# A change to a kernel

A Trainium2 kernel in raw Bass. Each change is traced through the code before it is run; then its result is given, and at the end why.

## The inputs

From the reference program:

~~~python
kernel_name = 'mk_flamingo_gated_d1_seqx_r4_92af99'
~~~

The reference program's inputs, by name, type and shape:

~~~text
x: float32 [4, 512, 512]
ctx_2048: float32 [4, 512, 512]
g_xattn: float32 [1]
g_ffn: float32 [1]
L0_xattn_Wq: float32 [512, 512]
L0_xattn_bq: float32 [512]
L0_xattn_Wk: float32 [512, 512]
L0_xattn_bk: float32 [512]
L0_xattn_Wv: float32 [512, 512]
L0_xattn_bv: float32 [512]
L0_xattn_Wo: float32 [512, 512]
L0_xattn_bo: float32 [512]
L0_ffn_weight: float32 [512, 512]
L0_ffn_scale_weight: float32 [512]
L0_ffn_bias: float32 [512]
~~~

## The kernel

This version passes the check below. Parts that the changes do not touch are left out, as marked.

~~~python
from contextlib import ExitStack
import concourse.bass as bass
from concourse import mybir
F32 = mybir.dt.float32
F32R = mybir.dt.float32r
ALU = mybir.AluOpType
ACT = mybir.ActivationFunctionType
AXIS_X = mybir.AxisListType.X
P = 128
B, S, D = 4, 512, 512
H, HD = 16, 32
KC = D // P
QH = P // HD
TILES = 2
TOK = TILES * P
CHUNKS = B * S // TOK
PER_B = S // TOK
OCT = 8
OCTS = P // OCT
PAIRS = OCT // 2
HT = H * TILES
BANK = 512
GROUPS = QH
GT = TOK // GROUPS
ROUNDS_A_BANK = BANK // (2 * GROUPS * H)
POOL_OCTS = 6
ACT_TOKENS = OCT // 2
EPS = 1e-5
HI, LO = 0, 1
DMA = 16
MOVES = GROUPS * QH
WARM = (12,)
def reached(engine, semaphore, value):
    if not (isinstance(value, int) and value <= 0):
        engine.wait_ge(semaphore, value)
def gated_attention_kernel(nc, x, ctx_t, g_attn, g_ffn, wq_t, bq, wk_t, bk, wv_t, bv, wo_t, bo,
                           wf_t, scale, bf, v_scratch, out):
    stack = ExitStack()
    with stack:
        def sb(name, shape, dt=F32):
            return stack.enter_context(nc.sbuf_tensor(name, shape, dt))
        def psum(name, banks=1):
            return stack.enter_context(nc.psum_tensor(name, [P, banks * BANK], F32))
        def sem(name):
            return stack.enter_context(nc.semaphore(name))
        weights = {n: sb(f"{n}_parts", [P, 2, KC, D], F32R) for n in ("wv", "wq", "wk", "wo", "wf")}
        ident = sb("ident", [P, P])
        same_token = sb("same_token", [P, OCT])
        bq_col, bk_col = sb("bq_col", [P, KC]), sb("bk_col", [P, KC])
        bv_row, bo_row, bf_row = sb("bv_row", [P, D]), sb("bo_row", [P, D]), sb("bf_row", [P, D])
        scale_row = sb("scale_row", [P, D])
        gates = sb("gates", [P, 2])
        tanh_g = sb("tanh_g", [P, 2])
        minus_half = sb("minus_half", [P, TILES])
# ... lines 55 to 59 left out
        rstd = [sb(f"rstd{i}", [P, TILES]) for i in (1, 2)]
        ctx_raw = sb("ctx_raw", [P, KC, TOK])
        ctx_parts = sb("ctx_parts", [P, 2, KC, TOK], F32R)
        xa_parts = sb("xa_parts", [P, 2, KC, TOK], F32R)
        x2_parts = sb("x2_parts", [P, 2, KC, TOK], F32R)
        q_t, k_t = sb("q_t", [P, GROUPS, KC, GT]), sb("k_t", [P, GROUPS, KC, GT])
        v_or_norm = sb("v_or_norm", [P, TILES, D])
        v_rows = x2_norm = v_or_norm
        q_pad = sb("q_pad", [P, GROUPS, QH, KC, GT])
        k_rows = sb("k_rows", [P, QH, KC, GT])
        k_keys = sb("k_keys", [P, GT, H])
        v_keys = sb("v_keys", [P, TILES * OCTS, HD])
        turned = sb("turned", [P, OCTS, 2, 2, H])
        peak = sb("peak", [P, OCTS, 2])
        probs = sb("probs", [P, OCTS, 2, H])
        total = sb("total", [P, OCTS, 2])
        inv_total = sb("inv_total", [P, OCTS, 2])
        probs_t = sb("probs_t", [P, OCTS, HT])
        spread = sb("spread", [P, OCTS, HT, OCT])
        late = sb("late", [P, 2, TOK * KC])
        x2_spare = sb("x2_spare", [P, TILES, D])
        wf_raw = sb("wf_raw", [P, KC, D // 2])
        attn_t = late[:, 0].rearrange("p (k n) -> p k n", k=KC)
        x2 = late[:, 1].rearrange("p (t n) -> p t n", t=TILES)
        spread_flat = spread[:].rearrange("p o h t -> p (o h t)").rearrange("p (s w) -> p s w", s=2)
        w_raw = [w.rearrange("p (k n) -> p k n", k=KC) for w in (
            spread_flat[:, 0], spread_flat[:, 1], late[:].rearrange("p a n -> p (a n)"))]
        acc = [psum(f"acc{i}") for i in range(2)]
        turn_ps = [psum(f"turn_ps{i}") for i in range(2)]
        score_ps = [psum(f"score_ps{i}") for i in range(2)]
        attn_ps = psum("attn_ps", 2)
        last_tile = ((acc[1], slice(0, D // 2)), (attn_ps, slice(D // 2, D)))
        biases_in, bv_in, consts_in = sem("biases_in"), sem("bv_in"), sem("consts_in")
        gates_in, scale_in = sem("gates_in"), sem("scale_in")
        x_in, res_in, ctx_in = sem("x_in"), sem("res_in"), sem("ctx_in")
        q_moved, k_moved, k_laid = sem("q_moved"), sem("k_moved"), sem("k_laid")
        q_saved = sem("q_saved")
        k_saved = sem("k_saved")
        v_saved, v_in = sem("v_saved"), sem("v_in")
        y_saved = [sem(f"y_saved{t}") for t in range(TILES)]
        y_spare_saved = sem("y_spare_saved")
        sp_passed, dve_passed = sem("sp_passed"), sem("dve_passed")
        zeroed, consts_made, gates_done, rows_scaled = (
            sem("zeroed"), sem("consts_made"), sem("gates_done"), sem("rows_scaled"))
        w_scaled, w_hi, w_lo = sem("w_scaled"), sem("w_hi"), sem("w_lo")
        v_mm, q_mm, k_mm, o_mm, f_mm = (sem(n) for n in ("v_mm", "q_mm", "k_mm", "o_mm", "f_mm"))
        score_mm, attn_mm, x1_turned, x2_turned = (
            sem(n) for n in ("score_mm", "attn_mm", "x1_turned", "x2_turned"))
        v_out, q_out, k_out, o_out, f_out, a_out = (
            sem(n) for n in ("v_out", "q_out", "k_out", "o_out", "f_out", "a_out"))
        x1_hi, x1_lo, x2_hi, x2_lo, ctx_hi, ctx_lo, at_hi, at_lo = (
            sem(n) for n in ("x1_hi", "x1_lo", "x2_hi", "x2_lo", "ctx_hi", "ctx_lo", "at_hi", "at_lo"))
        s_turned, s_peak, s_sub, s_exp, s_total, s_inv, s_probs, s_back = (
            sem(n) for n in ("s_turned", "s_peak", "s_sub", "s_exp", "s_total", "s_inv", "s_probs", "s_back"))
        spread_dve, spread_pool, spread_act = sem("spread_dve"), sem("spread_pool"), sem("spread_act")
# ... lines 115 to 119 left out
        n_done = [sem(f"n{i}_done") for i in (1, 2)]
        res_biased, x2_biased = sem("res_biased"), sem("x2_biased")
        q_scratch = nc.dram_tensor("q_scratch", (P, KC * TOK), F32, kind="Internal").ap()
        k_scratch = nc.dram_tensor("k_scratch", (P, KC * TOK), F32, kind="Internal").ap()
        x_rows = x.rearrange("b s d -> (b s) d")
        out_rows = out.rearrange("b s d -> (b s) d")
        def tiles_of(rows, c):
            return rows[bass.ds(c * TOK, TOK), :].rearrange("(t p) n -> p t n", p=P)
        def by_rows(w):
            return w.rearrange("(k p) n -> p k n", p=P)
        W_ORDER = [("wk", wk_t, 0, (0, P, D // 2)), ("wv", wv_t, 2, (0, D // 2)), ("wq", wq_t, 1, (0, D // 2)),
                   ("wo", wo_t, 0, (0, D // 2)), ("wf", wf_t, 3, (0, D // 2))]
        WK, WV, WQ, WO, WF = range(len(W_ORDER))
        def piece(w, n, j):
            starts = (*W_ORDER[n][3], D)
            return w[:, :, starts[j]:starts[j + 1]]
        def attn_rows(t, q):
            return attn_t[HD * q:HD * (q + 1), :, GT * t:GT * (t + 1)].rearrange("p m (o e) -> p m o e", e=OCT)
        def attn_block(t, q):
            return attn_ps[HD * t:HD * (t + 1), :].rearrange("p (o q m e) -> p q m o e", q=QH, m=KC, e=OCT)[:, q]
        def raw_piece(n, j):
            if n == WF:
                return (x2_spare[:].rearrange("p t (k n) -> p (t k) n", k=KC // TILES), wf_raw[:])[j]
            return piece(w_raw[W_ORDER[n][2]], n, j)
        def pieces_to(n, j):
            return sum(len(W_ORDER[m][3]) for m in range(n)) + j + 1
        w_in = {(n, j): sem(f"{w[0]}_in{j}") for n, w in enumerate(W_ORDER) for j in range(len(w[3]))}
        block = stack.enter_context(nc.Block())
        def steps(engine, step, ahead=2):
            step(0)
            step(1)
            with engine.Fori(2, CHUNKS - ahead) as i:
                step(i)
            for i in range(CHUNKS - ahead, CHUNKS + 1):
                step(i)
        def exists(c):
            return not isinstance(c, int) or 0 <= c < CHUNKS
        def first(c):
            return isinstance(c, int) and c == 0
        def final(c):
            return isinstance(c, int) and c == CHUNKS - 1
        def late_f(c):
            return isinstance(c, int) and c == CHUNKS - 3
        def at_parts(c):
            return x2_parts if first(c) else xa_parts
        def shared_spread(c):
            return first(c) or final(c)
        def x2_of(c):
            return x2_spare if isinstance(c, int) and c == CHUNKS - 2 else x2
        def f_banks(c, t):
            if final(c) and t == TILES - 1:
                return last_tile
            if isinstance(c, int) and c >= CHUNKS - 3:
                return ((score_ps[t], slice(0, D)),)
            return ((acc[t], slice(0, D)),)
        def groups_of(c, tile, engine):
            each = GROUPS // TILES
            if not final(c):
                return range(tile * each, (tile + 1) * each) if engine == "act" else ()
            return (tile * each + (0 if engine == "act" else 1),)
        @block.sync
        def _(sp):
            def load_x(c):
                reached(sp, x1_turned, TILES * c)
                sp.sem_inc(sp_passed, 1)
                sp.dma_start(x_norm[:], tiles_of(x_rows, c)).then_inc(x_in, DMA)
            def load_res(c):
                reached(sp, o_out, TILES * c)
                sp.sem_inc(sp_passed, 1)
                sp.dma_start(x_res[:], tiles_of(x_rows, c)).then_inc(res_in, DMA)
            def load_ctx(c):
                reached(sp, ctx_lo, c)
                sp.sem_inc(sp_passed, 1)
                sp.dma_start(ctx_raw[:], ctx_t[:, bass.ds(c * TOK, TOK)].rearrange(
                    "(k p) n -> p k n", p=P)).then_inc(ctx_in, DMA)
            def save_q(c):
                sp.wait_ge(q_out, KC * (c + 1))
                reached(sp, q_moved, DMA * GROUPS * c)
                sp.sem_inc(sp_passed, 1)
                sp.dma_start(q_scratch[:], q_t[:].rearrange("p t m n -> p (t m n)")).then_inc(q_saved, DMA)
            def load_q(c):
                sp.wait_ge(q_saved, DMA * (c + 1))
                sp.sem_inc(sp_passed, 1)
                reached(sp, score_mm, 2 * c)
                for t in range(GROUPS):
                    sp.dma_start(q_pad[HD * t:HD * (t + 1), t].rearrange("p q m n -> p q (m n)"),
                                 q_scratch[:].rearrange("(q d) (t x) -> t d q x", q=QH, t=GROUPS)[t]
                                 ).then_inc(q_moved, DMA)
            def save_k(c):
                sp.wait_ge(k_out, KC * (c + 1))
                reached(sp, k_moved, DMA * GROUPS * c)
                sp.sem_inc(sp_passed, 1)
                sp.dma_start(k_scratch[:], k_t[:].rearrange("p t m n -> p (t m n)")).then_inc(k_saved, DMA)
            def load_k(c):
                sp.wait_ge(k_saved, DMA * (c + 1))
                sp.sem_inc(sp_passed, 1)
                reached(sp, k_laid, c)
                for t in range(GROUPS):
                    sp.dma_start(k_rows[HD * t:HD * (t + 1)].rearrange("p q m n -> p q (m n)"),
                                 k_scratch[:].rearrange("(q d) (t x) -> t d q x", q=QH, t=GROUPS)[t]
                                 ).then_inc(k_moved, DMA)
            def save_v(c):
                sp.wait_ge(v_out, TILES * (c + 1))
                sp.sem_inc(sp_passed, 1)
                sp.dma_start(tiles_of(v_scratch, c), v_rows[:]).then_inc(v_saved, DMA)
            def load_v(c):
                sp.wait_ge(v_saved, DMA * (c + 1))
                reached(sp, attn_mm, 2 * c)
                sp.sem_inc(sp_passed, 1)
                sp.dma_start(v_keys[:], v_scratch[bass.ds(c * TOK, TOK), :].rearrange(
                    "(o t) (g d) -> (t g) o d", t=OCT, d=HD)).then_inc(v_in, DMA)
            def save_y(c, tiles=range(TILES)):
                for t in tiles:
                    for n, (_, cols) in enumerate(f_banks(c, t)):
                        sp.wait_ge(f_out, TILES * c + t + n + 1)
                        sp.sem_inc(sp_passed, 1)
                        sp.dma_start(out_rows[bass.ds(c * TOK + P * t, P), cols], x2_of(c)[:, t, cols]
                                     ).then_inc(y_saved[t] if x2_of(c) is x2 else y_spare_saved, DMA)
            def load_w(n, j):
                _, w, slot, _ = W_ORDER[n]
                for m in range(n):
                    if W_ORDER[m][2] == slot:
                        sp.wait_ge(w_lo, pieces_to(m, len(W_ORDER[m][3]) - 1))
                sp.dma_start(raw_piece(n, j), piece(by_rows(w), n, j)).then_inc(w_in[n, j], DMA)
# ... lines 244 to 282 left out
            def sync_step(i):
# ... lines 284 to 300 left out
                if exists(i - 1) and not late_f(i - 1):
                    save_y(i - 1)
                if exists(i + 1):
                    load_v(i + 1)
                if exists(i + 3):
                    load_x(i + 3)
            steps(sp, sync_step, ahead=3)
            sp.wait_ge(v_saved, DMA * CHUNKS)
            for t in range(TILES):
                sp.wait_ge(y_saved[t], DMA * (CHUNKS - 1 + (len(last_tile) - 1 if t == TILES - 1 else 0)))
            sp.wait_ge(y_spare_saved, DMA * TILES)
        @block.tensor
        def _(pe):
            def bank_free(user, c, b):
                if user in ("v", "o", "f"):
                    pe.wait_ge({"v": v_out, "o": o_out, "f": f_out}[user], TILES * c + b + 1)
                elif user:
                    pe.wait_ge({"q": q_out, "k": k_out}[user], KC * c + 2 * (b + 1))
            def product(dst, left, right, low_ready=None, right_low_ready=None, right_low_last=False):
                mixed = ((LO, HI), (HI, LO)) if right_low_last else ((HI, LO), (LO, HI))
# ... lines 321 to 327 left out
                return last
            def rows_layer(parts, w, done, high_ready, low_ready=None, banks=lambda t: ((acc[t], slice(0, D)),),
                           tiles=range(TILES), w_low_ready=None):
                for t in tiles:
                    high_ready(t)
                    for n, (bank, cols) in enumerate(banks(t)):
                        product(bank[:, cols], lambda a, k: parts[:, a, k, P * t:P * (t + 1)],
                                lambda b, k: weights[w][:, b, k, cols],
                                (lambda: low_ready(t)) if low_ready and n == 0 else None,
                                w_low_ready if t == 0 else None, bool(w_low_ready)).then_inc(done, 1)
            def cols_layer(w, parts, done, prev, prev_c, w_new=None, low_ready=None, blocks=range(2)):
                for b in blocks:
                    bank_free(prev, prev_c, b)
                    for m in (2 * b, 2 * b + 1):
# ... lines 342 to 345 left out
                            def w_low_ready(ready=ready):
                                pe.wait_ge(w_lo, ready)
                        last = product(acc[b][:, TOK * (m % 2):TOK * (m % 2 + 1)],
                                       lambda a, k: weights[w][:, a, k, P * m:P * (m + 1)],
                                       lambda c, k: parts[:, c, k, :],
                                       w_low_ready, low_ready if m == 0 else None)
                    last.then_inc(done, 1)
            def turn(src, done, t):
                for k in range(KC):
                    last = pe.transpose(turn_ps[t][:, P * k:P * (k + 1)], src[:, t, P * k:P * (k + 1)], ident[:])
                last.then_inc(done, 1)
            def turn_x1(c, prev):
                for t in range(TILES):
                    pe.wait_ge(n_done[0], TILES * c + t + 1)
                    prev(t)
                    turn(x_norm, x1_turned, t)
            def turn_x2(c, prev, tiles=range(TILES)):
                for t in tiles:
                    pe.wait_ge(n_done[1], TILES * c + t + 1)
                    prev(t)
                    turn(x2_norm, x2_turned, t)
            def x1_read(c):
                return lambda t: pe.wait_ge(x1_lo, TILES * c + t + 1)
            def x2_read(c):
                return lambda t: pe.wait_ge(x2_lo, TILES * c + t + 1)
            def v_layer(c, prev="q", t_done=None):
                def high_ready(t):
                    if t_done and t == 1:
                        t_done()
                    bank_free(prev, c, t)
                    if first(c) and t == 0:
                        pe.wait_ge(w_hi, pieces_to(WV, 1))
                rows_layer(ctx_parts, "wv", v_mm, high_ready,
                           w_low_ready=(lambda: pe.wait_ge(w_lo, pieces_to(WV, 1))) if first(c) else None)
            def q_layer(c, prev="k", prev_c=None, w_new=None, blocks=range(2)):
                if 0 in blocks:
                    pe.wait_ge(x1_lo, TILES * (c + 1))
                cols_layer("wq", xa_parts, q_mm, prev, c if prev_c is None else prev_c, w_new, blocks=blocks)
            def k_layer(c, prev, prev_c, blocks=range(2)):
                if first(c):
                    pe.wait_ge(ctx_hi, c + 1)
                    cols_layer("wk", ctx_parts, k_mm, prev, prev_c, WK, lambda: pe.wait_ge(ctx_lo, c + 1))
                else:
                    pe.wait_ge(ctx_lo, c + 1)
                    cols_layer("wk", ctx_parts, k_mm, prev, prev_c, blocks=blocks)
            def o_layer(c, prev, prev_c):
                def high_ready(t):
                    pe.wait_ge(at_hi, TILES * c + t + 1)
                    bank_free(prev, prev_c, t)
                rows_layer(at_parts(c), "wo", o_mm, high_ready, lambda t: pe.wait_ge(at_lo, TILES * c + t + 1))
            def f_layer(c, prev, prev_c):
                def high_ready(t):
                    pe.wait_ge(x2_hi, TILES * c + t + 1)
                    bank_free(prev, prev_c, t)
                rows_layer(x2_parts, "wf", f_mm, high_ready, lambda t: pe.wait_ge(x2_lo, TILES * c + t + 1))
            def late_f_tile(c, t, within=None):
                def high_ready(t):
                    pe.wait_ge(x2_hi, TILES * c + t + 1)
                    if late_f(c):
                        pe.wait_ge(s_turned, TILES * (CHUNKS - 1) + t + 1)
                    elif final(c) and t == TILES - 1:
                        pe.wait_ge(o_out, TILES * CHUNKS)
                        pe.wait_ge(at_hi, TILES * CHUNKS)
                    else:
                        pe.wait_ge(f_out, TILES * (c - 1) + t + 1)
                def low_ready(t):
                    if within:
                        within()
                    pe.wait_ge(x2_lo, TILES * c + t + 1)
                rows_layer(x2_parts, "wf", f_mm, high_ready, low_ready, lambda t: f_banks(c, t), (t,))
            def score(c):
                pe.wait_ge(q_moved, DMA * GROUPS * (c + 1))
                pe.wait_ge(k_laid, c + 1)
                for b in range(2):
                    reached(pe, s_turned, 2 * c if isinstance(c, int) and c == 0 else 2 * c - 1 + b)
                    for o in range(ROUNDS_A_BANK):
                        for pair in range(PAIRS):
                            n = PAIRS * (ROUNDS_A_BANK * b + o) + pair
                            last = pe.matmul(
                                score_ps[b][HD * pair:HD * (pair + 1), P * o:P * (o + 1)],
                                k_keys[:, 2 * n:2 * n + 2].rearrange("p s g -> p (s g)"),
                                q_pad[:].rearrange("p t q m (n s) -> p (t q m) n s", s=2)[:, :, n],
                                start=True, stop=True)
                    last.then_inc(score_mm, 1)
            def attend(c):
                pe.wait_ge(v_in, DMA * (c + 1))
                reached(pe, a_out, MOVES * c)
                for b, spread_done in enumerate((spread_dve, spread_pool)):
                    if shared_spread(c) and b == 0:
                        pe.wait_ge(spread_dve, c + 1)
                        pe.wait_ge(spread_act, 1 if first(c) else 2)
                    elif not shared_spread(c):
                        pe.wait_ge(spread_done, c + 1 if b == 0 else c)
                    for o in range(ROUNDS_A_BANK):
                        for t in range(GROUPS):
                            eight = ROUNDS_A_BANK * b + o
                            last = pe.matmul(
                                attn_ps[HD * t:HD * (t + 1), P * eight:P * (eight + 1)],
                                v_keys[:, GT // OCT * t + eight, :],
                                spread[:, GROUPS // TILES * eight + t // TILES, H * (t % TILES):H * (t % TILES + 1), :],
                                start=True, stop=True)
                    last.then_inc(attn_mm, 1)
            def keep_clock(count):
                for _ in range(count):
                    pe.matmul(score_ps[0][:, :P], ident[:], ident[:], start=True, stop=True)
            pe.wait_ge(consts_made, 1)
            keep_clock(WARM[0])
            k_layer(0, None, 0)
# ... lines 454 to 492 left out
            def last_tensor_step(i):
                late_f_tile(i - 2, 0, lambda: turn_x2(i - 2, x2_read(i - 3), (1,)))
                o_layer(i - 1, "o", i - 2)
                late_f_tile(i - 2, 1, lambda: turn_x2(i - 1, x2_read(i - 2), (0,)))
                late_f_tile(i - 1, 0, lambda: turn_x2(i - 1, x2_read(i - 2), (1,)))
                late_f_tile(i - 1, 1)
            steps(pe, tensor_step)
        @block.scalar
        def _(act):
            def high(dst, src):
                return nc.scalar.activation(dst, src, ACT.Identity)
            def turned_hi(parts, ready, done, c, free, tiles=range(TILES)):
                for t in tiles:
                    act.wait_ge(ready, TILES * c + t + 1)
                    free(t)
                    high(parts[:, HI, :, P * t:P * (t + 1)],
                         turn_ps[t][:].rearrange("p (k n) -> p k n", k=KC)).then_inc(done, 1)
            def x1_high(c):
                def free(t):
                    if exists(c - 2) and not first(c - 2):
                        act.wait_ge(o_mm, TILES * (c - 1))
                    else:
                        reached(act, q_mm, 2 * c)
                turned_hi(xa_parts, x1_turned, x1_hi, c, free)
            def x2_high(c, tiles=range(TILES)):
                def free(t):
                    reached(act, f_mm, TILES * (c - 1) + t + 1 if isinstance(c, int) and c > 0 else TILES * c)
                turned_hi(x2_parts, x2_turned, x2_hi, c, free, tiles)
            def ctx_high(c):
                act.wait_ge(ctx_in, DMA * (c + 1))
                reached(act, v_mm, 2 * c)
                high(ctx_parts[:, HI], ctx_raw[:]).then_inc(ctx_hi, 1)
            def exp(c):
                act.wait_ge(s_sub, c + 1)
                nc.scalar.activation(probs[:], probs[:], ACT.Exp).then_inc(s_exp, 1)
            def spread_some(c):
                act.wait_ge(s_back, c + 1)
                reached(act, attn_mm, 2 * c)
                if first(c):
                    act.wait_ge(w_lo, pieces_to(WO, 1))
                    act.wait_ge(consts_made, 2)
                for e in range(ACT_TOKENS):
                    last = nc.scalar.activation(spread[:, :, :, e], probs_t[:], ACT.Identity,
                                                scale=same_token[:, e:e + 1])
                last.then_inc(spread_act, 1)
            def cols_bias(c, dst, bias, ready, taken, each, done, blocks):
                if 0 in blocks:
# ... lines 540 to 547 left out
            def q_bias(c, blocks=range(2)):
                cols_bias(c, q_t, bq_col, q_mm, q_saved, DMA, q_out, blocks)
            def k_bias(c, blocks=range(2)):
                cols_bias(c, k_t, bk_col, k_mm, k_saved, DMA, k_out, blocks)
            def lay_keys(c):
                act.wait_ge(k_moved, DMA * GROUPS * (c + 1))
                reached(act, score_mm, 2 * c)
                nc.scalar.activation(k_keys[:].rearrange("p n (m q) -> p n m q", q=QH),
                                     k_rows[:].rearrange("p q m n -> p n m q"), ACT.Identity).then_inc(k_laid, 1)
# ... lines 557 to 565 left out
            def attn_high(c, tile):
                if tile == 0 and not first(c):
                    act.wait_ge(q_mm, 2 * (c + 2) if exists(c + 1) else 2 * CHUNKS)
                if final(c):
                    act.wait_ge(a_out, MOVES * c + QH * (tile + 1))
                    act.wait_ge(a_out_dve, QH * (tile + 1))
                else:
                    act.wait_ge(a_out, MOVES * c + MOVES // TILES * (tile + 1))
                high(at_parts(c)[:, HI, :, P * tile:P * (tile + 1)],
                     attn_t[:, :, P * tile:P * (tile + 1)]).then_inc(at_hi, 1)
            def w_high(n, j):
                name = W_ORDER[n][0]
                if n == WF:
                    act.wait_ge(w_scaled, j + 1)
                else:
                    act.wait_ge(w_in[n, j], DMA)
                high(piece(weights[name][:, HI], n, j), raw_piece(n, j)).then_inc(w_hi, 1)
# ... lines 583 to 646 left out
        def _(dve):
            def low(dst, src, hi):
                return nc.vector.tensor_tensor(dst, src, hi.bitcast(F32), ALU.subtract)
            def turned_lo(parts, hi_done, done, c, tiles=range(TILES)):
                for t in tiles:
                    dve.wait_ge(hi_done, TILES * c + t + 1)
                    n = slice(P * t, P * (t + 1))
                    low(parts[:, LO, :, n], turn_ps[t][:].rearrange("p (k n) -> p k n", k=KC),
                        parts[:, HI, :, n]).then_inc(done, 1)
            def row_stats(which, src, c, t):
                if which == 0 and t == 0:
                    dve.wait_ge(x_in, DMA * (c + 1))
                if which == 1:
                    dve.wait_ge(o_out, TILES * c + t + 1)
                nc.vector.bn_stats(stats[which][:, t, :], src[:, t, :]).then_inc(n_stats[which], 1)
            def variance(which, c, tiles):
# ... lines 663 to 669 left out
                nc.vector.tensor_scalar(var_eps[which][:, t], moments[which][:, t, 1], EPS, None,
                                        ALU.add).then_inc(n_eps[which], len(tiles))
            def norm_stats(which, src, c, tiles=(0, 1)):
                for t in tiles:
                    row_stats(which, src, c, t)
                variance(which, c, tiles)
            def norm_apply(which, src, dst, c, tiles=(0, 1)):
                dve.wait_ge(n_rstd[which], TILES * c + tiles[-1] + 1)
                for t in tiles:
                    nc.vector.tensor_scalar(dst[:, t, :], src[:, t, :], moments[which][:, t, 0:1],
                                            rstd[which][:, t:t + 1], ALU.subtract, ALU.mult
                                            ).then_inc(n_done[which], 1)
            def second_stats(c, t):
                norm_stats(1, x2_of(c), c, (t,))
            def second_apply(c, t):
                if t == 0:
                    dve.wait_ge(v_saved, DMA * (c + 2 if exists(c + 1) else CHUNKS))
                norm_apply(1, x2_of(c), x2_norm, c, (t,))
            def scale_w(j):
                dve.wait_ge(w_in[WF, j], DMA)
                raw = raw_piece(WF, j)
                nc.vector.tensor_tensor(raw, raw, scale_row[:, D // 2 * j:D // 2 * (j + 1)].unsqueeze(1)
                                        .broadcast_to([P, KC, D // 2]), ALU.mult).then_inc(w_scaled, 1)
            def w_low(n, j):
                name = W_ORDER[n][0]
                dve.wait_ge(w_hi, pieces_to(n, j))
                low(piece(weights[name][:, LO], n, j), raw_piece(n, j),
                    piece(weights[name][:, HI], n, j)).then_inc(w_lo, 1)
            def v_bias(c, t):
                dve.wait_ge(v_mm, TILES * c + t + 1)
                if exists(c - 2):
                    dve.wait_ge(x2_turned, TILES * (c - 1))
                else:
                    reached(dve, v_saved, DMA * c)
                nc.vector.tensor_tensor(v_rows[:, t, :], acc[t][:], bv_row[:], ALU.add).then_inc(v_out, 1)
            def scores_turn(c):
                flat = turned[:].rearrange("p o a b g -> p (o a b g)")
                for b in range(2):
                    dve.wait_ge(score_mm, 2 * c + b + 1)
                    nc.vector.transpose(
                        flat[:, BANK * b:BANK * (b + 1)].rearrange("p (e s x) -> p e s x", s=2, x=HT),
                        score_ps[b][:].rearrange("p (e x s) -> p e s x", x=HT, s=2)).then_inc(s_turned, 1)
            def own(token):
                return turned[:, :, token, token, :]
            def softmax_a(c):
                dve.wait_ge(s_turned, 2 * (c + 1))
                for s in range(2):
                    nc.vector.tensor_reduce(peak[:, :, s], own(s), AXIS_X, ALU.max).then_inc(s_peak, 1)
                for s in range(2):
                    dve.wait_ge(s_peak, 2 * c + s + 1)
                    last = nc.vector.tensor_tensor(probs[:, :, s, :], own(s),
                                                   peak[:, :, s].unsqueeze(2).broadcast_to([P, OCTS, H]),
                                                   ALU.subtract)
                last.then_inc(s_sub, 1)
            def softmax_b(c):
                dve.wait_ge(s_exp, c + 1)
                nc.vector.tensor_reduce(total[:], probs[:], AXIS_X, ALU.add).then_inc(s_total, 1)
                dve.wait_ge(s_total, c + 1)
                nc.vector.reciprocal(inv_total[:], total[:]).then_inc(s_inv, 1)
                dve.wait_ge(s_inv, c + 1)
                nc.vector.tensor_tensor(probs[:], probs[:], inv_total[:].unsqueeze(3).broadcast_to([P, OCTS, 2, H]),
                                        ALU.mult).then_inc(s_probs, 1)
                dve.wait_ge(s_probs, c + 1)
                nc.vector.transpose(probs_t[:].rearrange("p o c -> p (o c)"),
                                    probs[:].rearrange("p o s g -> p (o s g)")).then_inc(s_back, 1)
            def spread_first(c):
                dve.wait_ge(s_back, c + 1)
                reached(dve, attn_mm, 2 * c)
                if shared_spread(c):
                    nc.vector.tensor_tensor(
                        spread[:, :, :, ACT_TOKENS:].rearrange("p o h t -> p (o h) t"),
                        probs_t[:].rearrange("p o h -> p (o h)").unsqueeze(2).broadcast_to(
                            [P, OCTS * HT, OCT - ACT_TOKENS]),
                        same_token[:, ACT_TOKENS:].unsqueeze(1).broadcast_to([P, OCTS * HT, OCT - ACT_TOKENS]),
                        ALU.mult).then_inc(spread_dve, 1)
                    return
                n = OCTS - POOL_OCTS
                nc.vector.tensor_tensor(
                    spread[:, :n].rearrange("p o h t -> p (o h) t"),
                    probs_t[:, :n].rearrange("p o h -> p (o h)").unsqueeze(2).broadcast_to([P, n * HT, OCT]),
                    same_token[:].unsqueeze(1).broadcast_to([P, n * HT, OCT]), ALU.mult).then_inc(spread_dve, 1)
            def attn_low(c, t):
                dve.wait_ge(at_hi, TILES * c + t + 1)
                n = slice(P * t, P * (t + 1))
                low(at_parts(c)[:, LO, :, n], attn_t[:, :, n], at_parts(c)[:, HI, :, n]).then_inc(at_lo, 1)
            def attn_some(c, tile):
                if tile == 0:
                    dve.wait_ge(attn_mm, 2 * (c + 1))
                    dve.wait_ge(at_lo, TILES * c)
                for t in groups_of(c, tile, "dve"):
                    for q in range(QH):
                        nc.vector.tensor_copy(attn_rows(t, q), attn_block(t, q)).then_inc(a_out_dve, 1)
            def f_residual(c, t):
                dve.wait_ge(x2_biased, TILES * c + t + 1)
                for n, (bank, cols) in enumerate(f_banks(c, t)):
                    dve.wait_ge(f_mm, TILES * c + t + n + 1)
                    nc.vector.scalar_tensor_tensor(x2_of(c)[:, t, cols], bank[:, cols], tanh_g[:, 1:2],
                                                   x2_of(c)[:, t, cols], ALU.mult, ALU.add).then_inc(f_out, 1)
            def o_residual(c, t):
                if x2_of(c) is x2:
                    reached(dve, y_saved[t], DMA * (c - 1 if final(c) else c))
                dve.wait_ge(o_mm, TILES * c + t + 1)
                dve.wait_ge(res_biased, TILES * c + t + 1)
                nc.vector.scalar_tensor_tensor(x2_of(c)[:, t, :], acc[t][:], tanh_g[:, 0:1], x_res[:, t, :],
                                               ALU.mult, ALU.add).then_inc(o_out, 1)
            dve.wait_ge(ctx_hi, 1)
            low(ctx_parts[:, LO], ctx_raw[:], ctx_parts[:, HI]).then_inc(ctx_lo, 1)
# ... lines 777 to 804 left out
            def second_step():
# ... lines 806 to 812 left out
                for row, n in ((bo_row, 0), (bf_row, 1)):
                    nc.vector.tensor_scalar(row[:], row[:], tanh_g[:, n:n + 1], None, ALU.mult).then_inc(rows_scaled, 1)
                dve.wait_ge(scale_in, DMA)
                scale_w(0)
# ... lines 817 to 897 left out
        def _(pool):
            def root(which, c, first=0, count=TILES):
                t = slice(first, first + count)
                pool.wait_ge(n_eps[which], TILES * c + first + count)
                nc.gpsimd.tensor_tensor(rstd[which][:, t], var_eps[which][:, t], minus_half[:, t],
                                        ALU.pow).then_inc(n_rstd[which], count)
            def ctx_low(c):
                pool.wait_ge(ctx_hi, c + 1)
                nc.gpsimd.tensor_tensor(ctx_parts[:, LO], ctx_raw[:], ctx_parts[:, HI].bitcast(F32),
                                        ALU.subtract).then_inc(ctx_lo, 1)
            def res_bias(c):
                pool.wait_ge(res_in, DMA * (c + 1))
                for t in range(TILES):
                    nc.gpsimd.tensor_tensor(x_res[:, t, :], x_res[:, t, :], bo_row[:], ALU.add
                                            ).then_inc(res_biased, 1)
            def x2_bias(c):
                for t in range(TILES):
                    pool.wait_ge(n_done[1], TILES * c + t + 1)
                    nc.gpsimd.tensor_tensor(x2_of(c)[:, t, :], x2_of(c)[:, t, :], bf_row[:], ALU.add
                                            ).then_inc(x2_biased, 1)
            def spread_last(c):
                pool.wait_ge(s_back, c + 1)
                reached(pool, attn_mm, 2 * c)
                first = OCTS - POOL_OCTS
                nc.gpsimd.tensor_tensor(
                    spread[:, first:].rearrange("p o h t -> p (o h) t"),
                    probs_t[:, first:].rearrange("p o h -> p (o h)").unsqueeze(2).broadcast_to(
                        [P, POOL_OCTS * HT, OCT]),
                    same_token[:].unsqueeze(1).broadcast_to([P, POOL_OCTS * HT, OCT]),
                    ALU.mult).then_inc(spread_pool, 1)
            made = sem("made")
            nc.gpsimd.memset(ident[:], 0.0).then_inc(made, 1)
            nc.gpsimd.memset(same_token[:], 1.0).then_inc(made, 1)
            nc.gpsimd.memset(minus_half[:], -0.5).then_inc(made, 1)
            pool.wait_ge(made, 3)
            nc.gpsimd.affine_select(out=ident[:], in_=ident[:], compare_op=ALU.not_equal, fill=1.0, base=0,
                                    pattern=[[-1, P]], channel_multiplier=1).then_inc(consts_made, 1)
            nc.gpsimd.affine_select(out=same_token[:], in_=same_token[:], compare_op=ALU.is_ge, fill=0.0, base=0,
                                    pattern=[[-H, OCT]], channel_multiplier=1).then_inc(made, 1)
            pool.wait_ge(made, 4)
            nc.gpsimd.affine_select(out=same_token[:], in_=same_token[:], compare_op=ALU.is_ge, fill=0.0,
                                    base=H - 1, pattern=[[H, OCT]], channel_multiplier=-1).then_inc(consts_made, 1)
            nc.gpsimd.memset(q_pad[:], 0.0).then_inc(zeroed, 1)
            root(0, 0)
            ctx_low(1)
            root(0, 1)
            def pool_step(i):
                if exists(i) and not shared_spread(i):
                    spread_last(i)
                if exists(i - 1):
# ... lines 948 to 953 left out
                if exists(i):
                    if first(i):
                        ctx_low(2)
                        pool.wait_ge(rows_scaled, 2)
                    res_bias(i)
                if exists(i + 2) and not first(i):
                    ctx_low(i + 2)
            steps(pool, pool_step)
def kernel(**inputs):
# ... lines 963 to 967 left out
    def cols(v):
        return v.reshape(KC, P).T
# ... lines 970 to 982 left out
    args = [nc.dram_tensor(k, v.shape, _mybir.dt.from_np(v.dtype), kind="ExternalInput").ap()
            for k, v in arrays.items()]
    args.append(nc.dram_tensor("v_scratch", (B * S, D), _mybir.dt.float32, kind="Internal").ap())
    args.append(nc.dram_tensor("out", (B, S, D), _mybir.dt.float32, kind="ExternalOutput").ap())
# ... lines 987 to 990 left out
~~~

## The check

Each version is built for the chip and then run in the instruction-level simulator with its race detector on. The run must end, and the outputs must be finite and agree with the reference within bounds. A version can fail by a data race, a semaphore race, a deadlock, NaN or inf, wrong values, a read of memory that it has not written, or a refusal by the build. The simulator fills memory that was never written with NaN and refuses most reads of bytes that still belong to an earlier tile.

## Change 1, to the kernel above

~~~diff
--- before.py
+++ after.py
@@ -22,13 +22,17 @@
 BANK = 512
 GROUPS = QH
 GT = TOK // GROUPS
-ROUNDS_A_BANK = BANK // (2 * GROUPS * H)
+ROWS = P // 2
+ROW_TOK = OCT // 2
+EIGHTS = GT // OCT
+PAD = ROWS // HD
+ACT_TOKENS = ROW_TOK // 2
 POOL_OCTS = 6
-ACT_TOKENS = OCT // 2
 EPS = 1e-5
 HI, LO = 0, 1
 DMA = 16
 MOVES = GROUPS * QH
+V_SAVED = 4 * DMA
 WARM = (12,)
 def reached(engine, semaphore, value):
     if not (isinstance(value, int) and value <= 0):
@@ -45,7 +49,8 @@
             return stack.enter_context(nc.semaphore(name))
         weights = {n: sb(f"{n}_parts", [P, 2, KC, D], F32R) for n in ("wv", "wq", "wk", "wo", "wf")}
         ident = sb("ident", [P, P])
-        same_token = sb("same_token", [P, OCT])
+        same_token = sb("same_token", [P, ROW_TOK])
+        one_of_oct = sb("one_of_oct", [P, OCT])
         bq_col, bk_col = sb("bq_col", [P, KC]), sb("bk_col", [P, KC])
         bv_row, bo_row, bf_row = sb("bv_row", [P, D]), sb("bo_row", [P, D]), sb("bf_row", [P, D])
         scale_row = sb("scale_row", [P, D])
@@ -65,7 +70,7 @@
         q_t, k_t = sb("q_t", [P, GROUPS, KC, GT]), sb("k_t", [P, GROUPS, KC, GT])
         v_or_norm = sb("v_or_norm", [P, TILES, D])
         v_rows = x2_norm = v_or_norm
-        q_pad = sb("q_pad", [P, GROUPS, QH, KC, GT])
+        q_pad = sb("q_pad", [P, PAD, QH, KC, GT])
         k_rows = sb("k_rows", [P, QH, KC, GT])
         k_keys = sb("k_keys", [P, GT, H])
         v_keys = sb("v_keys", [P, TILES * OCTS, HD])
@@ -75,15 +80,16 @@
         total = sb("total", [P, OCTS, 2])
         inv_total = sb("inv_total", [P, OCTS, 2])
         probs_t = sb("probs_t", [P, OCTS, HT])
-        spread = sb("spread", [P, OCTS, HT, OCT])
+        spread = sb("spread", [P, OCTS, HT, ROW_TOK])
+        raw_spare = sb("raw_spare", [P, KC * D])
         late = sb("late", [P, 2, TOK * KC])
         x2_spare = sb("x2_spare", [P, TILES, D])
         wf_raw = sb("wf_raw", [P, KC, D // 2])
         attn_t = late[:, 0].rearrange("p (k n) -> p k n", k=KC)
         x2 = late[:, 1].rearrange("p (t n) -> p t n", t=TILES)
-        spread_flat = spread[:].rearrange("p o h t -> p (o h t)").rearrange("p (s w) -> p s w", s=2)
+        spread_flat = spread[:].rearrange("p o h t -> p (o h t)")
         w_raw = [w.rearrange("p (k n) -> p k n", k=KC) for w in (
-            spread_flat[:, 0], spread_flat[:, 1], late[:].rearrange("p a n -> p (a n)"))]
+            spread_flat, raw_spare[:], late[:].rearrange("p a n -> p (a n)"))]
         acc = [psum(f"acc{i}") for i in range(2)]
         turn_ps = [psum(f"turn_ps{i}") for i in range(2)]
         score_ps = [psum(f"score_ps{i}") for i in range(2)]
@@ -125,6 +131,8 @@
         out_rows = out.rearrange("b s d -> (b s) d")
         def tiles_of(rows, c):
             return rows[bass.ds(c * TOK, TOK), :].rearrange("(t p) n -> p t n", p=P)
+        def v_halves(c):
+            return v_scratch[bass.ds(c * TOK, TOK), :].rearrange("(r n) d -> r n d", r=2)
         def by_rows(w):
             return w.rearrange("(k p) n -> p k n", p=P)
         W_ORDER = [("wk", wk_t, 0, (0, P, D // 2)), ("wv", wv_t, 2, (0, D // 2)), ("wq", wq_t, 1, (0, D // 2)),
@@ -134,9 +142,11 @@
             starts = (*W_ORDER[n][3], D)
             return w[:, :, starts[j]:starts[j + 1]]
         def attn_rows(t, q):
-            return attn_t[HD * q:HD * (q + 1), :, GT * t:GT * (t + 1)].rearrange("p m (o e) -> p m o e", e=OCT)
+            return attn_t[HD * q:HD * (q + 1), :, GT * t:GT * (t + 1)].rearrange(
+                "p m (o e) -> p m o e", e=ROW_TOK)
         def attn_block(t, q):
-            return attn_ps[HD * t:HD * (t + 1), :].rearrange("p (o q m e) -> p q m o e", q=QH, m=KC, e=OCT)[:, q]
+            return attn_ps[HD * t:HD * (t + 1), :].rearrange(
+                "p (o q m e) -> p q m o e", q=QH, m=KC, e=ROW_TOK)[:, q]
         def raw_piece(n, j):
             if n == WF:
                 return (x2_spare[:].rearrange("p t (k n) -> p (t k) n", k=KC // TILES), wf_raw[:])[j]
@@ -202,7 +212,7 @@
                 sp.sem_inc(sp_passed, 1)
                 reached(sp, score_mm, 2 * c)
                 for t in range(GROUPS):
-                    sp.dma_start(q_pad[HD * t:HD * (t + 1), t].rearrange("p q m n -> p q (m n)"),
+                    sp.dma_start(q_pad[HD * t:HD * (t + 1), t % PAD].rearrange("p q m n -> p q (m n)"),
                                  q_scratch[:].rearrange("(q d) (t x) -> t d q x", q=QH, t=GROUPS)[t]
                                  ).then_inc(q_moved, DMA)
             def save_k(c):
@@ -221,13 +231,18 @@
             def save_v(c):
                 sp.wait_ge(v_out, TILES * (c + 1))
                 sp.sem_inc(sp_passed, 1)
-                sp.dma_start(tiles_of(v_scratch, c), v_rows[:]).then_inc(v_saved, DMA)
+                for half in range(2):
+                    for r in range(2):
+                        part = 2 * half + r
+                        sp.dma_start(v_halves(c)[r].rearrange("(t h n) d -> h n t d", t=TILES, h=2)[half],
+                                     v_rows[HD * part:HD * (part + 1)]).then_inc(v_saved, DMA)
             def load_v(c):
-                sp.wait_ge(v_saved, DMA * (c + 1))
+                sp.wait_ge(v_saved, V_SAVED * (c + 1))
                 reached(sp, attn_mm, 2 * c)
                 sp.sem_inc(sp_passed, 1)
-                sp.dma_start(v_keys[:], v_scratch[bass.ds(c * TOK, TOK), :].rearrange(
-                    "(o t) (g d) -> (t g) o d", t=OCT, d=HD)).then_inc(v_in, DMA)
+                for r in range(2):
+                    sp.dma_start(v_keys[ROWS * r:ROWS * (r + 1)], v_halves(c)[r].rearrange(
+                        "(o e) (g d) -> (e g) o d", e=ROW_TOK, d=HD)).then_inc(v_in, DMA)
             def save_y(c, tiles=range(TILES)):
                 for t in tiles:
                     for n, (_, cols) in enumerate(f_banks(c, t)):
@@ -305,7 +320,7 @@
                 if exists(i + 3):
                     load_x(i + 3)
             steps(sp, sync_step, ahead=3)
-            sp.wait_ge(v_saved, DMA * CHUNKS)
+            sp.wait_ge(v_saved, V_SAVED * CHUNKS)
             for t in range(TILES):
                 sp.wait_ge(y_saved[t], DMA * (CHUNKS - 1 + (len(last_tile) - 1 if t == TILES - 1 else 0)))
             sp.wait_ge(y_spare_saved, DMA * TILES)
@@ -416,17 +431,19 @@
             def score(c):
                 pe.wait_ge(q_moved, DMA * GROUPS * (c + 1))
                 pe.wait_ge(k_laid, c + 1)
-                for b in range(2):
-                    reached(pe, s_turned, 2 * c if isinstance(c, int) and c == 0 else 2 * c - 1 + b)
-                    for o in range(ROUNDS_A_BANK):
-                        for pair in range(PAIRS):
-                            n = PAIRS * (ROUNDS_A_BANK * b + o) + pair
+                reached(pe, s_turned, 2 * c)
+                for o in range(EIGHTS):
+                    for pair in range(PAIRS):
+                        n = GT // 2 * (pair // 2) + ROW_TOK * o + 2 * (pair % 2)
+                        for r in range(2):
+                            half = slice(ROWS * r, ROWS * (r + 1))
                             last = pe.matmul(
-                                score_ps[b][HD * pair:HD * (pair + 1), P * o:P * (o + 1)],
-                                k_keys[:, 2 * n:2 * n + 2].rearrange("p s g -> p (s g)"),
-                                q_pad[:].rearrange("p t q m (n s) -> p (t q m) n s", s=2)[:, :, n],
+                                score_ps[r][HD * pair:HD * (pair + 1), ROWS * o:ROWS * (o + 1)],
+                                k_keys[half, n:n + 2].rearrange("p s g -> p (s g)"),
+                                q_pad[half, :, :, :, n:n + 2].rearrange("p t q m s -> p (t q m) s"),
                                 start=True, stop=True)
-                    last.then_inc(score_mm, 1)
+                            if o == EIGHTS - 1 and pair == PAIRS - 1:
+                                last.then_inc(score_mm, 1)
             def attend(c):
                 pe.wait_ge(v_in, DMA * (c + 1))
                 reached(pe, a_out, MOVES * c)
@@ -436,14 +453,16 @@
                         pe.wait_ge(spread_act, 1 if first(c) else 2)
                     elif not shared_spread(c):
                         pe.wait_ge(spread_done, c + 1 if b == 0 else c)
-                    for o in range(ROUNDS_A_BANK):
+                    for eight in range(EIGHTS // 2 * b, EIGHTS // 2 * (b + 1)):
                         for t in range(GROUPS):
-                            eight = ROUNDS_A_BANK * b + o
-                            last = pe.matmul(
-                                attn_ps[HD * t:HD * (t + 1), P * eight:P * (eight + 1)],
-                                v_keys[:, GT // OCT * t + eight, :],
-                                spread[:, GROUPS // TILES * eight + t // TILES, H * (t % TILES):H * (t % TILES + 1), :],
-                                start=True, stop=True)
+                            for r in range(2):
+                                half = slice(ROWS * r, ROWS * (r + 1))
+                                last = pe.matmul(
+                                    attn_ps[HD * t:HD * (t + 1), BANK * r + ROWS * eight:BANK * r + ROWS * (eight + 1)],
+                                    v_keys[half, EIGHTS * t + eight, :],
+                                    spread[half, GROUPS // TILES * eight + t // TILES,
+                                           H * (t % TILES):H * (t % TILES + 1), :],
+                                    start=True, stop=True)
                     last.then_inc(attn_mm, 1)
             def keep_clock(count):
                 for _ in range(count):
@@ -683,7 +702,7 @@
                 norm_stats(1, x2_of(c), c, (t,))
             def second_apply(c, t):
                 if t == 0:
-                    dve.wait_ge(v_saved, DMA * (c + 2 if exists(c + 1) else CHUNKS))
+                    dve.wait_ge(v_saved, V_SAVED * (c + 2 if exists(c + 1) else CHUNKS))
                 norm_apply(1, x2_of(c), x2_norm, c, (t,))
             def scale_w(j):
                 dve.wait_ge(w_in[WF, j], DMA)
@@ -700,14 +719,14 @@
                 if exists(c - 2):
                     dve.wait_ge(x2_turned, TILES * (c - 1))
                 else:
-                    reached(dve, v_saved, DMA * c)
+                    reached(dve, v_saved, V_SAVED * c)
                 nc.vector.tensor_tensor(v_rows[:, t, :], acc[t][:], bv_row[:], ALU.add).then_inc(v_out, 1)
             def scores_turn(c):
-                flat = turned[:].rearrange("p o a b g -> p (o a b g)")
+                by_half = turned[:].rearrange("p (o r) a b g -> p r o (a b g)", r=2)
                 for b in range(2):
                     dve.wait_ge(score_mm, 2 * c + b + 1)
                     nc.vector.transpose(
-                        flat[:, BANK * b:BANK * (b + 1)].rearrange("p (e s x) -> p e s x", s=2, x=HT),
+                        by_half[:, b].rearrange("p e (s x) -> p e s x", s=2),
                         score_ps[b][:].rearrange("p (e x s) -> p e s x", x=HT, s=2)).then_inc(s_turned, 1)
             def own(token):
                 return turned[:, :, token, token, :]
@@ -739,15 +758,15 @@
                     nc.vector.tensor_tensor(
                         spread[:, :, :, ACT_TOKENS:].rearrange("p o h t -> p (o h) t"),
                         probs_t[:].rearrange("p o h -> p (o h)").unsqueeze(2).broadcast_to(
-                            [P, OCTS * HT, OCT - ACT_TOKENS]),
-                        same_token[:, ACT_TOKENS:].unsqueeze(1).broadcast_to([P, OCTS * HT, OCT - ACT_TOKENS]),
+                            [P, OCTS * HT, ROW_TOK - ACT_TOKENS]),
+                        same_token[:, ACT_TOKENS:].unsqueeze(1).broadcast_to([P, OCTS * HT, ROW_TOK - ACT_TOKENS]),
                         ALU.mult).then_inc(spread_dve, 1)
                     return
                 n = OCTS - POOL_OCTS
                 nc.vector.tensor_tensor(
                     spread[:, :n].rearrange("p o h t -> p (o h) t"),
-                    probs_t[:, :n].rearrange("p o h -> p (o h)").unsqueeze(2).broadcast_to([P, n * HT, OCT]),
-                    same_token[:].unsqueeze(1).broadcast_to([P, n * HT, OCT]), ALU.mult).then_inc(spread_dve, 1)
+                    probs_t[:, :n].rearrange("p o h -> p (o h)").unsqueeze(2).broadcast_to([P, n * HT, ROW_TOK]),
+                    same_token[:].unsqueeze(1).broadcast_to([P, n * HT, ROW_TOK]), ALU.mult).then_inc(spread_dve, 1)
             def attn_low(c, t):
                 dve.wait_ge(at_hi, TILES * c + t + 1)
                 n = slice(P * t, P * (t + 1))
@@ -922,21 +941,24 @@
                 nc.gpsimd.tensor_tensor(
                     spread[:, first:].rearrange("p o h t -> p (o h) t"),
                     probs_t[:, first:].rearrange("p o h -> p (o h)").unsqueeze(2).broadcast_to(
-                        [P, POOL_OCTS * HT, OCT]),
-                    same_token[:].unsqueeze(1).broadcast_to([P, POOL_OCTS * HT, OCT]),
+                        [P, POOL_OCTS * HT, ROW_TOK]),
+                    same_token[:].unsqueeze(1).broadcast_to([P, POOL_OCTS * HT, ROW_TOK]),
                     ALU.mult).then_inc(spread_pool, 1)
             made = sem("made")
             nc.gpsimd.memset(ident[:], 0.0).then_inc(made, 1)
-            nc.gpsimd.memset(same_token[:], 1.0).then_inc(made, 1)
+            nc.gpsimd.memset(one_of_oct[:], 1.0).then_inc(made, 1)
             nc.gpsimd.memset(minus_half[:], -0.5).then_inc(made, 1)
             pool.wait_ge(made, 3)
             nc.gpsimd.affine_select(out=ident[:], in_=ident[:], compare_op=ALU.not_equal, fill=1.0, base=0,
                                     pattern=[[-1, P]], channel_multiplier=1).then_inc(consts_made, 1)
-            nc.gpsimd.affine_select(out=same_token[:], in_=same_token[:], compare_op=ALU.is_ge, fill=0.0, base=0,
+            nc.gpsimd.affine_select(out=one_of_oct[:], in_=one_of_oct[:], compare_op=ALU.is_ge, fill=0.0, base=0,
                                     pattern=[[-H, OCT]], channel_multiplier=1).then_inc(made, 1)
             pool.wait_ge(made, 4)
-            nc.gpsimd.affine_select(out=same_token[:], in_=same_token[:], compare_op=ALU.is_ge, fill=0.0,
-                                    base=H - 1, pattern=[[H, OCT]], channel_multiplier=-1).then_inc(consts_made, 1)
+            nc.gpsimd.affine_select(out=one_of_oct[:], in_=one_of_oct[:], compare_op=ALU.is_ge, fill=0.0,
+                                    base=H - 1, pattern=[[H, OCT]], channel_multiplier=-1).then_inc(made, 1)
+            pool.wait_ge(made, 5)
+            nc.gpsimd.tensor_tensor(same_token[:], one_of_oct[:, :ROW_TOK], one_of_oct[:, ROW_TOK:], ALU.add
+                                    ).then_inc(consts_made, 1)
             nc.gpsimd.memset(q_pad[:], 0.0).then_inc(zeroed, 1)
             root(0, 0)
             ctx_low(1)
~~~

### Trace

1. Hunks in order.
   - Constants: ROWS=64, ROW_TOK=4, EIGHTS=8, PAD=2, ACT_TOKENS=2, V_SAVED=64.
   - Buffers: `same_token` [128,4], new `one_of_oct` [128,8], `q_pad` [128,2,4,4,64], `spread` [128,16,32,4], new `raw_spare` [128,2048]; `w_raw` slots 0 and 1 remapped.
   - Helpers: `v_halves`, `attn_rows` and `attn_block` with e=4.
   - SP: `load_q` index `t % PAD`; `save_v` makes four DMAs on `v_saved`; `load_v` makes two DMAs on `v_in`; final wait V_SAVED*CHUNKS.
   - PE: `score` writes `score_ps[r]` from row half r; `attend` writes bank r of `attn_ps`.
   - DVE: V_SAVED waits, `scores_turn` view, `spread_first` widths.
   - Pool: `spread_last` widths, `one_of_oct` built, then `same_token` by an add.

2. Space: `spread` goes from 16 KiB to 8 KiB per partition, `q_pad` from 16 KiB to 8 KiB, and `raw_spare` adds 8 KiB. The sum falls.

3. Weight staging: `spread_flat` is 16*32*4 = 2048 words, which is KC*D. Slot 1 (wq) moves to `raw_spare`, which only that load and its readers touch. Slot 0 (wk, wo) still lies under `spread`; ACT's first write there waits `w_lo, pieces_to(WO, 1)`. Part of the DVE startup is left out (vector_step, first_step), and nothing here turns on it.

4. Constants: `one_of_oct` gets a memset, two selects, and `pool.wait_ge(made, 5)` before the add, so the cross-core caution for consecutive Pool instructions is met by a semaphore. Row p has its one at p//16; adding columns 0:4 and 4:8 gives a one at (p%64)//16. `consts_made` still rises twice: ident and this add. ACT's reader of `same_token`, `spread_some`, waits 2 at chunk 0.

5. Does `score` match the transposes? For o=0, pair=3: n = 32*1+0+2 = 34, keys 34 and 35. Operands are rows 64r..64r+63, stationary 32 columns, moving [64,32,2], output partitions 96..127, columns 0..63 of `score_ps[r]`. At o=7 the columns end at 512, one full bank. Two row tiles write different banks, so the row-tile collision on the Trainium skill's PSUM page does not arise. Group t occupies rows 32t and block `t % PAD`; the other block of each row stays zero from the memset. `reached(pe, s_turned, 2 * c)` covers both banks' previous readers. The increments sit on the last pair for r=0 and r=1.

6. `scores_turn`: the input is [p, e=8, s=2, x=32], the output `by_half[:, b]` is oct index 2*e+b, with (s x) = 64 words. x = (t%2, q, m), b = t//2. `attend` reads oct `2*eight + t//2` and HT slice 16*(t%2). These agree. After the transpose back, row = 32*pair+16*s+g = 64r' + 16e + g with token 32r' + 4*eight + e in its group.

7. V layout: `save_v` part=2*half+r sends partition 32*part+n, tile t, that is token 128t+64half+32r+n, to position 64t+32half+n of half r. That is 32*group+n. `load_v` puts position 4*o+e, head g at row 64r+16e+g, column o; `attend` reads column 8*t+eight. This matches step 6. `attn_block` has o = 8*r+eight over 1024 columns and `attn_rows` places it at 4*o+e = 32r+4*eight+e. Values agree when the data are in time.

8. `attend` spread waits: b=0 covers eights 0..3, octs 0..7, within DVE's first 10 octs. b=1 takes the pool wait and covers 8..15. Both banks are written in b=0, and `reached(pe, a_out, MOVES * c)` precedes it. The printed DVE reader waits `attn_mm, 2 * (c + 1)`; attn_copy is left out. `attn_mm` rides on the r=1 matmul; the Trainium skill's TensorE page has MATMULs completing in program order, so it covers r=0.

9. `v_saved`: 64 per chunk. Printed waits are `V_SAVED * (c + 1)` in load, V_SAVED*c in `v_bias`, V_SAVED multiples in `second_apply`, and V_SAVED*8 at the end. All ask for complete totals, so four DMAs sharing the count do no harm at the chunk boundary.

10. `v_in`: is its wait scaled too? `load_v` runs `for r in range(2): sp.dma_start(v_keys[ROWS * r:ROWS * (r + 1)], ...).then_inc(v_in, DMA)`, giving 32 per chunk. `attend` keeps the context line `pe.wait_ge(v_in, DMA * (c + 1))`.
    - Chunk 0: wait 16, while two DMAs of 16 each are in flight. Either DMA's increments, or a mixture of both, can reach 16. The Trainium skill's DMA page says two DMAs in flight sharing one semaphore let a wait pass before the first has landed, and that DMAs on one queue are not ordered by it.
    - Chunk 1: wait 32, already reached after chunk 0's load; `load_v(1)` is not waited for at all.
    - Chunk 7: wait 128, reached after chunk 3.

11. Does anything else order the read? `attend` otherwise waits `a_out` and the spread semaphores. Those descend from `s_back`, scores, `q_moved` and `k_laid`, none of which carries completion of `load_v`. `load_v` waits `attn_mm, 2 * c`, which guards the overwrite only. tensor_step and sync_step are left out in part, yet the wait inside `attend` is printed in full. By contrast `q_moved` has four DMAs and its wait asks for DMA*GROUPS*(c+1), the full total.

12. The consequence has two faces: the wait at 16 can be met by different increments, with the second DMA's increment unordered with it, and PE's read of `v_keys` is unordered with the DMA writes. The wait comes before the read in PE's stream, at chunk 0.

13. Weighing: layouts, banks and space hold up. The one fault is the unscaled `v_in` wait, present on every schedule. The forecast is that the race detector objects first to the ambiguous wait on `v_in`, a semaphore race; a report of the data race on `v_keys` is the close second.

Verdict before the run: it fails with a semaphore race (chance of passing: 3 in 100).

### Result

The version failed with a semaphore race.

~~~text
SemaphoreRace: PE (I-817) waits for semaphore $114 v_in >= 16, which can be met by SP (I-110) (incremented it to 16) and also by SP (I-111) (incremented it to 32): on hardware the wait may pass after either.
~~~

## Trying a fix

Step 10 found this fault: I-110 and I-111, the two DMAs of `load_v`, raise `v_in` to 16 and 32, and PE's I-817 waits for 16. The wait in `attend` must ask for both DMAs of every chunk, `2 * DMA * (c + 1)`. No other printed wait uses `v_in`.

~~~diff
--- before.py
+++ after.py
@@ -446,5 +446,5 @@
                                 last.then_inc(score_mm, 1)
             def attend(c):
-                pe.wait_ge(v_in, DMA * (c + 1))
+                pe.wait_ge(v_in, 2 * DMA * (c + 1))
                 reached(pe, a_out, MOVES * c)
                 for b, spread_done in enumerate((spread_dve, spread_pool)):
~~~

Chunk c raises `v_in` by 32, so the wait now asks for everything loaded up to that chunk. `load_v(c + 1)` waits for `attn_mm` at `2 * (c + 1)`, so its increments come after this wait and cannot stand in for missing ones. The final total is 256, all of it supplied. No memory is added. What remains is a second fault hidden by the first, likely in a left-out reader of `v_saved` or `consts_made`; the printed layouts agree. Chance of passing: 90 in 100.

The patched version passed the check.

The run confirms the doubled wait: the patched version passes in the simulator, but was not run on a chip. The patch cures the fault. It asks for `load_v`'s full total and adds no order beyond it; both DMAs of a chunk may still run together, and nothing of the change is given up. The forecast's likely second fault in a left-out reader of `v_saved` or `consts_made` did not show.

## Why change 1 failed

The deciding rule is the one that step 10 rests on: when DMAs in flight share a semaphore, only their full total shows that the data of all have landed. Before the change `load_v` issued one DMA per chunk, and the next one waited for `attn_mm`, so `DMA * (c + 1)` was that total.

A chip would be harmed too: from the code, chunk 1's wait of 32 is already met by chunk 0's loads, so `attend` may read `v_keys` before its data land (not run).

The trace in hindsight. Step 10 decided it, and its totals hold when recounted: chunk 1 waits for 32, the total after chunk 0, and chunk 7 for 128, the total after chunk 3.

The result settles the doubt left in step 13, whether the ambiguous wait or the `v_keys` data race would be reported first. Step 12's second face, the unordered read of `v_keys`, has the same cause, and the doubled wait in the patched version closes it.

Step 8 names `attn_copy` as left out, and step 3 part of the DVE startup. The patched version passes with both as they were, so neither fails the check.

To carry over. When one DMA is split into several that increment the same semaphore, recompute every wait on that semaphore so that its count takes in all the DMAs whose completion it needs, and so that no other DMA still in flight can help to reach it. Here `v_saved` was rescaled in every printed wait and `v_in` was not.
